# A change to a kernel

A Trainium2 kernel in raw Bass. Each change is traced through the code before it is run; then its result is given, and at the end why.

## The inputs

From the reference program:

~~~python
kernel_name = 'mk_decoder_preln_d2_seqx_r8_7d9336'
~~~

The reference program's inputs, by name, type and shape:

~~~text
x: float32 [4, 256, 256]
itok_BxS_13_99985: int32 [4, 256]
ctx_2048: float32 [4, 256, 256]
L0_attn_w_qkv: float32 [256, 768]
L0_attn_w_out: float32 [256, 256]
L0_attn_decay_param: float32 [16]
L0_ffn_W_up: float32 [1024, 256]
L0_ffn_b_up: float32 [1024]
L0_ffn_W_down: float32 [128, 1024]
L0_ffn_b_down: float32 [128]
L0_ffn_W_q: float32 [1024, 128]
L0_ffn_keys: float32 [8, 45, 2, 64]
L0_ffn_down_embed: float32 [2048, 128]
L0_ffn_up_embed: float32 [2048, 256]
L1_attn_conv_w: float32 [3, 256, 192]
L1_attn_conv_b: float32 [192]
L1_attn_wq: float32 [64, 8, 64]
L1_attn_bq: float32 [8, 64]
L1_attn_wk: float32 [64, 8, 64]
L1_attn_bk: float32 [8, 64]
L1_attn_wv: float32 [64, 8, 64]
L1_attn_bv: float32 [8, 64]
L1_attn_wo: float32 [8, 64, 64]
L1_attn_bo: float32 [64]
L1_attn_proj_w: float32 [64, 256]
L1_attn_proj_b: float32 [256]
L1_xattn_Wq: float32 [256, 256]
L1_xattn_bq: float32 [256]
L1_xattn_Wkv: float32 [256, 512]
L1_xattn_bkv: float32 [512]
L1_xattn_Wp: float32 [256, 256]
L1_xattn_bp: float32 [256]
L1_ffn_gate_w: float32 [16, 256]
L1_ffn_bias: float32 [16]
L1_ffn_shared_w1: float32 [176, 256]
L1_ffn_shared_w3: float32 [176, 256]
L1_ffn_shared_w2: float32 [256, 176]
L1_ffn_w1: float32 [16, 176, 256]
L1_ffn_w3: float32 [16, 176, 256]
L1_ffn_w2: float32 [16, 256, 176]
~~~

## The kernel

This version passes the check below. Parts that the changes do not touch are left out, as marked.

~~~python
from contextlib import ExitStack
import numpy as np
import concourse.bass as bass
from concourse import mybir
F32 = mybir.dt.float32
BF16 = mybir.dt.bfloat16
I32 = mybir.dt.int32
I16 = mybir.dt.int16
U32 = mybir.dt.uint32
ALU = mybir.AluOpType
ACT = mybir.ActivationFunctionType
AX = mybir.AxisListType
P = 128
B, T, D = 4, 256, 256
N = B * T
NT = N // P
DC = D // P
HALF = 512
# ... lines 19 to 25 left out
        self.engine, self.semaphore, self.count = engine, semaphore, 0
    def on(self, engine):
        self.engine = engine
        return self
    def step(self, instruction):
        self.count += 1
        instruction.then_inc(self.semaphore, 1)
        self.engine.wait_ge(self.semaphore, self.count)
# ... lines 34 to 38 left out
    def sem(name):
        return ctx.enter_context(nc.semaphore(prefix + name))
# ... lines 41 to 62 left out
def norm_statistics(nc, eng, sh, t):
# ... lines 64 to 70 left out
    if t == NT - 1:
# ... lines 72 to 74 left out
        nc.vector.tensor_scalar(ln.rstd[:, :], ln.mv[:, :, 1], LN_EPS, None, ALU.add).then_inc(ln.var_ready, 1)
def norm_vector(nc, eng, ln, x, chain):
    eng.wait_ge(ln.rstd_ready, ln.norms + 1)
    for t in range(NT):
        nc.vector.tensor_scalar(ln.xn[:, t, :], x[:, t, :], ln.mv[:, t, 0:1], ln.rstd[:, t:t + 1],
                                ALU.subtract, ALU.mult).then_inc(ln.normed, 1)
# ... lines 81 to 97 left out
        sb, ps, sem = scope(nc, ctx, "st_")
# ... lines 99 to 117 left out
def linear_attention(nc, sh, i):
    x, xT, ident, cw = sh.x, sh.xT, sh.ident, sh.cw
    with ExitStack() as ctx:
        sb, ps, sem = scope(nc, ctx, "a0_")
# ... lines 122 to 141 left out
        out_ready, out_added = sem("out_ready"), sem("out_added")
# ... lines 143 to 155 left out
        def _(pool):
# ... lines 157 to 174 left out
            for c in range(DC):
                pool.wait_ge(scanned, c + 1)
                nc.gpsimd.tensor_tensor(kv[:, c, :], q[:, c, :], run_kv[:, c, :], ALU.mult).then_inc(qkv_ready, 1)
            norm_pool(nc, pool, ln, ln.norms + 1)
        @block.tensor
        def _(pe):
# ... lines 181 to 193 left out
            def context(n):
                if n >= 2:
                    pe.wait_ge(cw.taken, n - 1)
                g, j = divmod(n, 3)
                for d in range(DC):
# ... lines 199 to 202 left out
                    else:
                        c, h = divmod(g, NH)
# ... lines 205 to 222 left out
            for t in range(NT):
                h, n = divmod(t, HALF // P)
# ... lines 225 to 233 left out
            for t in range(NT):
# ... lines 235 to 240 left out
                last.then_inc(out_ready, 1)
# ... lines 242 to 244 left out
        def _(act):
            norm_scalar(nc, act, ln, lambda t: xT[:, :, t * P:(t + 1) * P])
            act.wait_ge(loaded, 48)
            nc.scalar.activation(decay[:, :], decay[:, :], ACT.Exp, scale=-1.0).then_inc(decay_exp, 1)
# ... lines 249 to 258 left out
            def take_context(n):
                act.wait_ge(cw.made, n + 1)
                g, j = divmod(n, 3)
                if j < 2:
                    nc.scalar.copy(cw.k[:, 2 * g + j, :], ln.turned[:, n % 2, 0:D]).then_inc(cw.taken, 1)
                else:
                    c, h = divmod(g, NH)
                    nc.scalar.activation(cw.vT[:, c, h * HALF:(h + 1) * HALF], ln.turned[:, n % 2, :], ACT.Identity,
                                         bias=cw.b_v[:, c:c + 1]).then_inc(cw.taken, 1)
# ... lines 268 to 276 left out
        def _(dve):
# ... lines 278 to 285 left out
            nc.vector.tensor_scalar(ln.rstd[:, :], ln.mv[:, :, 1], LN_EPS, None, ALU.add).then_inc(ln.var_ready, 1)
            norm_vector(nc, dve, ln, x, chain)
            dve.wait_ge(decay_exp, 1)
            chain.step(nc.vector.tensor_scalar(decay[:, :], decay[:, :], 1.0, None, ALU.add))
            chain.step(nc.vector.reciprocal(decay[:, :], decay[:, :]))
            dve.wait_ge(consts, 5)
            for c in range(DC):
                last = nc.vector.tensor_scalar(gain[:, c, :], gain[:, c, :], decay[:, c:c + 1], None, ALU.mult)
            chain.step(last)
            n = 0
            for i, (c, kind, h) in enumerate(groups):
                at = slice(h * HALF, (h + 1) * HALF)
                if kind == VALUE:
                    dve.wait_ge(projected, i + 1)
                    dve.wait_ge(phi_done, n)
                    nc.vector.tensor_tensor(kv[:, c, at], proj[:, i % 4, :], k[:, c, at], ALU.mult).then_inc(kv_done, 1)
                    continue
                dve.wait_ge(phi_parts, n + 1)
                nc.vector.scalar_tensor_tensor((k if kind == KEY else q)[:, c, at], exps[:, n % 4, :], 1.0,
                                               relus[:, n % 4, :], ALU.min, ALU.add).then_inc(phi_done, 1)
                n += 1
                if kind == QUERY and h == NH - 1:
                    dve.wait_ge(kv_done, NH * (c + 1))
                    dve.wait_ge(phi_done, n)
                    nc.vector.tensor_tensor_scan(run_k[:, c, :], gain[:, c, :], k[:, c, :], 0.0, ALU.mult, ALU.add)
                    chain.step(nc.vector.tensor_tensor_scan(run_kv[:, c, :], gain[:, c, :], kv[:, c, :], 0.0,
                                                            ALU.mult, ALU.add))
                    dve.sem_inc(scanned, 1)
                    nc.vector.tensor_tensor(k[:, c, :], q[:, c, :], run_k[:, c, :], ALU.mult).then_inc(qk_ready, 1)
# ... lines 315 to 319 left out
            for h in range(NH):
                for c in range(DC):
                    at = slice(h * HALF, (h + 1) * HALF)
                    dve.wait_ge(spread_ready, h * DC + c + 1)
                    nc.vector.tensor_tensor(q[:, c, at], proj[:, h * DC + c, :], kv[:, c, at], ALU.mult).then_inc(heads_ready, 1)
            for t in range(NT):
                dve.wait_ge(out_ready, t + 1)
                nc.vector.tensor_tensor(x[:, t, :], x[:, t, :], out[:, t % 2, 0:D], ALU.add).then_inc(out_added, 1)
                dve.wait_ge(out_added, t + 1)
                norm_statistics(nc, dve, sh, t)
EXPERTS_T = 4
# ... lines 331 to 334 left out
def token_experts(nc, sh, i):
    x, xT, ident, ctxT = sh.x, sh.xT, sh.ident, sh.ctxT
    with ExitStack() as ctx:
        sb, ps, sem = scope(nc, ctx, "m0_")
# ... lines 339 to 341 left out
        own = sb("own", [P, EXPERTS_T, DC, N])
# ... lines 343 to 347 left out
        up_ready, silu_ready, hid_ready, out_ready, out_added = (
            sem("up_ready"), sem("silu_ready"), sem("hid_ready"), sem("out_ready"), sem("out_added"))
# ... lines 350 to 355 left out
        def _(pool):
            for e in range(EXPERTS_T):
                pool.wait_ge(masks_ready, e + 1)
                pool.wait_ge(ln.copied, ln.tiles + NT)
                for c in range(DC):
                    last = nc.gpsimd.tensor_tensor(own[:, e, c, :], xT[:, c, :], mask[:, e, :], ALU.mult)
# ... lines 362 to 364 left out
        def _(pe):
            norm_tensor(nc, pe, ln, ident)
            pe.wait_ge(loaded, 32)
            for i, (e, f, h) in enumerate(groups):
# ... lines 369 to 371 left out
                for d in range(DC):
                    last = nc.tensor.matmul(up[:, i % 4, :], ctxT[:, d, e * D + f * P:e * D + (f + 1) * P],
                                            own[:, e, d, h * HALF:(h + 1) * HALF], start=(d == 0), stop=(d == DC - 1))
                last.then_inc(up_ready, 1)
            pe.wait_ge(hid_ready, len(groups))
            for t in range(NT):
# ... lines 378 to 384 left out
                last.then_inc(out_ready, 1)
# ... lines 386 to 392 left out
        def _(dve):
# ... lines 394 to 397 left out
            for e in range(EXPERTS_T):
# ... lines 399 to 402 left out
                else:
                    chain.step(nc.vector.tensor_scalar(mask[:, e, :], idf[:, :], float(e * PER_EXPERT), None, ALU.is_ge))
                    nc.vector.scalar_tensor_tensor(mask[:, e, :], idf[:, :], float((e + 1) * PER_EXPERT), mask[:, e, :],
                                                   ALU.is_lt, ALU.mult).then_inc(masks_ready, 1)
            for i, (e, f, h) in enumerate(groups):
                at = slice(h * HALF, (h + 1) * HALF)
                dve.wait_ge(silu_ready, i + 1)
                nc.vector.tensor_tensor(hid[:, e, f, at], up[:, i % 4, :], hid[:, e, f, at], ALU.mult).then_inc(hid_ready, 1)
            for t in range(NT):
                dve.wait_ge(out_ready, t + 1)
                nc.vector.tensor_tensor(x[:, t, :], x[:, t, :], out[:, t % 2, 0:D], ALU.add).then_inc(out_added, 1)
                dve.wait_ge(out_added, t + 1)
                norm_statistics(nc, dve, sh, t)
HEADS_R = 8
# ... lines 417 to 427 left out
    sb, ps, sem = scope(nc, ctx, "r0_")
# ... lines 429 to 435 left out
    sb, ps, sem = scope(nc, ctx, "p0_")
# ... lines 437 to 448 left out
def private_state(nc, sh, r, i):
    x, xT, ident = sh.x, sh.xT, sh.ident
    with ExitStack() as ctx:
        sb, ps, sem = scope(nc, ctx, "r1_")
# ... lines 453 to 502 left out
        def _(act):
            norm_scalar(nc, act, ln, lambda t: xT[:, :, t * P:(t + 1) * P])
            act.wait_ge(loaded, PRIVATE_LOADS)
            for n, (c, h) in enumerate(groups):
                act.wait_ge(up_ready, n + 1)
                nc.scalar.activation(wide[:, c, h * HALF:(h + 1) * HALF], up[:, n % 4, :], ACT.Silu,
                                     bias=b_up[:, c:c + 1]).then_inc(silu_ready, 1)
        @block.vector
        def _(dve):
# ... lines 512 to 517 left out
            for h in range(NH):
                dve.wait_ge(low_ready, h + 1)
                nc.vector.tensor_scalar(r.hT[:, h * HALF:(h + 1) * HALF], low[:, h, :], b_down[:, 0:1], None,
                                        ALU.add).then_inc(done, 1)
def weigh_experts(nc, sh, r):
    x, ident = sh.x, sh.ident
    with ExitStack() as ctx:
        sb, ps, sem = scope(nc, ctx, "r2_")
# ... lines 526 to 546 left out
        scale = sb("scale", [P, 2, HEADS_R])
# ... lines 548 to 555 left out
        wT_copied, out_ready, out_added = sem("wT_copied"), sem("out_ready"), sem("out_added")
        def place(v):
            k, h = divmod(v, HEADS_R)
            t, f = divmod(k, 2)
# ... lines 560 to 569 left out
        def _(pool):
# ... lines 571 to 579 left out
            def pool_weigh(n):
                pool.wait_ge(picked, n + 1)
                at = w[:, n % RING, 0:COLS[1]]
                nc.gpsimd.tensor_tensor(at, products(n), at, ALU.mult).then_inc(pool_weighted, 1)
            below_best(0)
            for v in range(PARTS_R):
# ... lines 586 to 597 left out
                nc.gpsimd.tensor_tensor(pairs[:, v % MADE, :].rearrange("p (a b) -> p a b", b=KEYS),
                                        a.broadcast_to([P, ROWS, KEYS]), b.broadcast_to([P, ROWS, KEYS]),
                                        ALU.mult).then_inc(pairs_made, 1)
# ... lines 601 to 607 left out
        def _(pe):
            pe.wait_ge(r.loaded, 32)
            def projections(k):
                t, f = divmod(k, 2)
# ... lines 612 to 619 left out
            def output(t):
# ... lines 621 to 627 left out
                last.then_inc(out_ready, 1)
# ... lines 629 to 656 left out
        def _(act):
# ... lines 658 to 667 left out
            def silu(v):
# ... lines 669 to 673 left out
                nc.scalar.activation(w[:, v % RING, 0:COLS[f]], w[:, v % RING, 0:COLS[f]], ACT.Silu,
                                     scale=scale[:, t % 2, h:h + 1]).then_inc(silu_done, 1)
            def copy_sums(k):
                t, f = divmod(k, 2)
                act.wait_ge(summed, HEADS_R * (k + 1))
                if f == 0 and t >= 1:
                    act.wait_ge(out_ready, t)
# ... lines 681 to 701 left out
        def _(dve):
# ... lines 703 to 710 left out
            def best_pairs(t):
# ... lines 712 to 716 left out
                chain.step(nc.vector.tensor_tensor(grid[:, :, :].rearrange("p h (a b) -> p h a b", b=TOP), a, b, ALU.mult))
# ... lines 718 to 720 left out
                chain.step(nc.vector.tensor_reduce(scale[:, t % 2, :], kept[:, t % 2, :, :], AX.X, ALU.add))
                chain.step(nc.vector.reciprocal(scale[:, t % 2, :], scale[:, t % 2, :]))
            def flat(a, f):
                return a.rearrange("p a b -> p (a b)")[:, 0:COLS[f]]
            def pick(v):
# ... lines 726 to 738 left out
                nc.vector.scalar_tensor_tensor(to, products(v), kept[:, t % 2, h, TOP - 1:TOP],
                                               flat(z[:, :, :], f), ALU.is_ge, ALU.mult).then_inc(picked, 1)
            def weigh(v):
# ... lines 742 to 745 left out
                nc.vector.tensor_tensor(w[:, v % RING, 0:COLS[f]], products(v), flat(chosen[:, (v - pool_count(v)) % 2, :, :], f),
                                        ALU.mult).then_inc(weighted, 1)
            def residual(t):
                dve.wait_ge(out_ready, t + 1)
                nc.vector.tensor_tensor(x[:, t, :], x[:, t, :], head_sum[:, 0, 0:D], ALU.add).then_inc(out_added, 1)
# ... lines 751 to 778 left out
        sb, ps, sem = scope(nc, ctx, "b0_")
# ... lines 780 to 790 left out
def convolve(nc, sh, s, i):
    x, ident = sh.x, sh.ident
    with ExitStack() as ctx:
        sb, ps, sem = scope(nc, ctx, "b1_")
# ... lines 795 to 835 left out
        def _(pe):
# ... lines 837 to 840 left out
            for part, m in ((0, 2 * WIDTH), (1, WIDTH)):
                for h in range(NH):
                    for n in range(TAPS * DC):
                        j, d = divmod(n, DC)
# ... lines 845 to 850 left out
            for h in range(NH):
                pe.wait_ge(conv_taken, h + 1)
                for c in range(CB):
                    for which in range(2):
                        if n >= 2:
                            pe.wait_ge(heads_taken, n - 1)
                        at = slice(which * WIDTH, (which + 1) * WIDTH)
# ... lines 858 to 872 left out
        def _(dve):
# ... lines 874 to 876 left out
            for h in range(NH):
                dve.wait_ge(conv_ready, h + 1)
                nc.vector.tensor_scalar(qk[:, h * HALF:(h + 1) * HALF], acc[:, h, :], conv_b[:, 0:1], None,
                                        ALU.add).then_inc(conv_taken, 1)
            for h in range(NH):
                dve.wait_ge(conv_ready, NH + h + 1)
                nc.vector.tensor_scalar(v[0:WIDTH, h * HALF:(h + 1) * HALF], acc[0:WIDTH, 2 + h, :], conv_b[0:WIDTH, 1:2],
                                        None, ALU.add).then_inc(conv_taken, 1)
            n = 0
            for h in range(NH):
                for c in range(CB):
                    for dst, bias, scale in ((s.qh, b_q, HD_B ** -0.5), (s.kh, b_k, 1.0)):
                        dve.wait_ge(heads_ready, n + 1)
                        nc.vector.tensor_scalar(dst[:, c, h * HALF:(h + 1) * HALF], acc[:, 4 + n % 2, :], bias[:, c:c + 1],
                                                scale, ALU.add, ALU.mult).then_inc(heads_taken, 1)
                        n += 1
def attend_in_blocks(nc, sh, s):
    x, ident = sh.x, sh.ident
    with ExitStack() as ctx:
        sb, ps, sem = scope(nc, ctx, "b2_")
# ... lines 897 to 900 left out
        scores = ps("scores", [P, 2, 2, HALF])
# ... lines 902 to 905 left out
        scored, masked, shifted, exp_done, sum_ready, probs_ready = (
            sem("scored"), sem("masked"), sem("shifted"), sem("exp_done"), sem("sum_ready"), sem("probs_ready"))
        turned_ready, turned_copied, mixed_ready, mixed_copied = (
            sem("turned_ready"), sem("turned_copied"), sem("mixed_ready"), sem("mixed_copied"))
        joined_ready, joined_copied, out_ready, out_added = (
            sem("joined_ready"), sem("joined_copied"), sem("out_ready"), sem("out_added"))
        block = ctx.enter_context(nc.Block())
        @block.gpsimd
        def _(pool):
            nc.gpsimd.memset(joined[WIDTH:WIDTH + 1, :, :], 1.0).then_inc(ones_ready, 1)
            pool.wait_ge(ones_ready, 1)
            for t in range(NT):
                pool.wait_ge(sum_ready, t + 1)
                nc.gpsimd.tensor_tensor(p[:, t % 2, :, :], p[:, t % 2, :, :],
                                        row_sum[:, t % 2, :].rearrange("p (h o) -> p h o", o=1).broadcast_to([P, HEADS_B, P]),
                                        ALU.mult).then_inc(probs_ready, 1)
            norm_pool(nc, pool, sh.ln, sh.ln.norms + 1)
        @block.tensor
        def _(pe):
            def score(t):
                if t >= 2:
                    pe.wait_ge(masked, t - 1)
                for h in range(HEADS_B):
                    c, j = divmod(h, 2)
                    at = slice(j * HD_B, (j + 1) * HD_B)
                    last = nc.tensor.matmul(scores[:, t % 2, j, c * P:(c + 1) * P], s.qh[at, c, t * P:(t + 1) * P],
                                            s.kh[at, c, t * P:(t + 1) * P], start=True, stop=True)
                last.then_inc(scored, 1)
# ... lines 934 to 942 left out
            def mix(t):
# ... lines 944 to 946 left out
                for h in range(HEADS_B):
                    c, j = divmod(h, 2)
# ... lines 949 to 960 left out
            def project(t):
                pe.wait_ge(joined_copied, t + 1)
                nc.tensor.matmul(out[:, 0, 0:D], joined[:, t % 2, :], s.proj[:, :], start=True, stop=True).then_inc(out_ready, 1)
# ... lines 964 to 977 left out
        def _(act):
            def exps(t):
                act.wait_ge(shifted, t + 1)
                nc.scalar.activation(p[:, t % 2, :, :], p[:, t % 2, :, :], ACT.Exp).then_inc(exp_done, 1)
# ... lines 982 to 992 left out
        def _(dve):
            chain = sh.chain.on(dve)
            def prepare(t):
                dve.wait_ge(scored, t + 1)
                if t >= 2:
                    dve.wait_ge(turned_ready, t - 1)
                nc.vector.tensor_tensor(p[:, t % 2, :, :], scores[:, t % 2, :, :].rearrange("p j (c n) -> p (j c) n", n=P),
                                        s.mask[:, :].rearrange("p (o n) -> p o n", o=1).broadcast_to([P, HEADS_B, P]),
                                        ALU.add).then_inc(masked, 1)
                dve.wait_ge(masked, t + 1)
                chain.step(nc.vector.tensor_reduce(row_max[:, t % 2, :], p[:, t % 2, :, :], AX.X, ALU.max))
# ... lines 1004 to 1006 left out
            def sums(t):
                dve.wait_ge(exp_done, t + 1)
                chain.step(nc.vector.tensor_reduce(row_sum[:, t % 2, :], p[:, t % 2, :, :], AX.X, ALU.add))
                nc.vector.reciprocal(row_sum[:, t % 2, :], row_sum[:, t % 2, :]).then_inc(sum_ready, 1)
            def residual(t):
                dve.wait_ge(joined_ready, t + 1)
                nc.vector.tensor_scalar(joined[0:WIDTH, t % 2, :], out[0:WIDTH, 0, 0:P], s.b_o[:, 0:1], None,
                                        ALU.add).then_inc(joined_copied, 1)
                dve.wait_ge(out_ready, t + 1)
                nc.vector.tensor_tensor(x[:, t, :], x[:, t, :], out[:, 0, 0:D], ALU.add).then_inc(out_added, 1)
# ... lines 1017 to 1030 left out
HEADS_C = 16
HD_C = D // HEADS_C
# ... lines 1033 to 1036 left out
WC = HEADS_C * PARTS * HD_C // P
def head_rows(a, at):
    return a[:, at, :].rearrange("p t (h d) -> p (t h) d", d=HD_C)
def head_scales(nc, chain, a, at, scale, inverse):
    chain.step(nc.vector.tensor_reduce(scale[:, at, :].rearrange("p t h -> p (t h)"), head_rows(a, at), AX.X, ALU.max,
                                       apply_absolute_value=True))
    chain.step(nc.vector.tensor_scalar(scale[:, at, :], scale[:, at, :], 1.0 / LEVELS, SCALE_LEAST, ALU.mult, ALU.max))
    chain.step(nc.vector.reciprocal(inverse[:, at, :], scale[:, at, :]))
def by_head(a, at):
    tiles = at.stop - at.start
    return a[:, at, :].rearrange("p t (h o) -> p (t h) o", o=1).broadcast_to([P, tiles * HEADS_C, HD_C])
def quantise_context(nc, dve, chain, cw, kv):
# ... lines 1049 to 1051 left out
    for half in range(2):
        at = slice(half * NT // 2, (half + 1) * NT // 2)
        rows = head_rows(cw.k, at)
        chain.step(nc.vector.tensor_tensor(cw.k[:, at, :], cw.k[:, at, :], cw.b_k[:, :].rearrange("p (o d) -> p o d", o=1).broadcast_to([P, NT // 2, D]),
                                           ALU.add))
        head_scales(nc, chain, cw.k, at, cw.scale, cw.inverse)
        chain.step(nc.vector.tensor_tensor(rows, rows, by_head(cw.inverse, at), ALU.mult))
        chain.step(nc.vector.tensor_scalar(cw.k[:, at, :], cw.k[:, at, :], ROUND, ROUND, ALU.add, ALU.subtract))
        chain.step(nc.vector.tensor_scalar(cw.k[:, at, :], cw.k[:, at, :], LEVELS, -LEVELS, ALU.min, ALU.max))
        chain.step(nc.vector.tensor_tensor(rows, rows, by_head(cw.scale, at), ALU.mult))
        chain.step(nc.vector.tensor_copy(part(at, 0), rows))
        chain.step(nc.vector.tensor_tensor(rows, rows, part(at, 0), ALU.subtract))
        chain.step(nc.vector.tensor_copy(part(at, 1), rows))
        nc.vector.tensor_tensor(part(at, 2), rows, part(at, 1), ALU.subtract).then_inc(kv.split, 1)
    chain.step(nc.vector.tensor_reduce(kv.v_scale[:, :], cw.vT[:, :, :], AX.X, ALU.max, apply_absolute_value=True))
    chain.step(nc.vector.tensor_scalar(kv.v_scale[:, :], kv.v_scale[:, :], 1.0 / LEVELS, SCALE_LEAST, ALU.mult, ALU.max))
    chain.step(nc.vector.reciprocal(cw.v_inverse[:, :], kv.v_scale[:, :]))
    for c in range(DC):
        last = nc.vector.tensor_scalar(cw.vT[:, c, :], cw.vT[:, c, :], cw.v_inverse[:, c:c + 1], ROUND, ALU.mult, ALU.add)
    chain.step(last)
    chain.step(nc.vector.tensor_scalar(cw.vT[:, :, :], cw.vT[:, :, :], ROUND, None, ALU.subtract))
    nc.vector.tensor_scalar(kv.vTb[:, :, :], cw.vT[:, :, :], LEVELS, -LEVELS, ALU.min, ALU.max).then_inc(kv.rounded, 1)
def context_weights(nc, ctx, sh):
    sb, ps, sem = scope(nc, ctx, "cw_")
    cw = sh.cw = Buffers()
    cw.b_k, cw.b_v = sb("b_k", [P, D]), sb("b_v", [P, DC])
    cw.k, cw.vT = sb("k", [P, NT, D]), sb("vT", [P, DC, N])
    cw.scale, cw.inverse, cw.v_inverse = sb("scale", [P, NT, HEADS_C]), sb("inverse", [P, NT, HEADS_C]), sb("v_inverse", [P, DC])
    cw.loaded, cw.made, cw.taken = sem("loaded"), sem("made"), sem("taken")
def context_parts(nc, ctx, sh):
    sb, ps, sem = scope(nc, ctx, "kv_")
    kv = sh.kv = Buffers()
    kv.parts = sb("parts", [P, NT, HEADS_C, PARTS, HD_C], BF16)
    kv.vTb, kv.v_scale = sb("vTb", [P, DC, N], BF16), sb("v_scale", [P, DC])
    kv.zeroed, kv.split, kv.rounded = sem("zeroed"), sem("split"), sem("rounded")
CONTEXT_LOADS = 3 * 16
CONTEXT_ITEMS = NT + DC * NH
CONTEXT_FIRST = 9
def load_context(sp, sh, i):
    cw = sh.cw
    for dst, src in ((cw.w_kv[:, :, :], i["w_kv"]), (cw.b_k[:, :], i["b_kc"].broadcast_to([P, D])), (cw.b_v[:, :], i["b_v"])):
        sp.dma_start(dst, src).then_inc(cw.loaded, 16)
def cross_attention(nc, sh, i):
    with ExitStack() as ctx:
        sb, ps, sem = scope(nc, ctx, "c0_")
        s = Buffers()
        s.qT = sb("qT", [P, WC, N], BF16)
        s.kT = sb("kT", [P, WC, N], BF16)
        s.v = sb("v", [P, NT, D], BF16)
        s.q_scale = sb("q_scale", [P, NT, HEADS_C])
        s.v_scale = sh.kv.v_scale
        s.placed = sb("placed", [P, 2, WC, 2, P], BF16)
        s.q_placed, s.placed_zeroed = sem("q_placed"), sem("placed_zeroed")
        s.w_p = sb("w_p", [P, DC, D])
        s.b_p = sb("b_p", [1, D])
        s.ones = sb("ones", [1, P])
        quantise(nc, sh, s, i)
        attend(nc, sh, s)
def quantise(nc, sh, s, i):
    x, xT, ident, identb, kv = sh.x, sh.xT, sh.ident, sh.identb, sh.kv
    with ExitStack() as ctx:
        sb, ps, sem = scope(nc, ctx, "c1_")
        ln = norm_buffers(sb, ps, sh)
        w_q, b_q = sb("w_q", [P, DC, D]), sb("b_q", [P, D])
        q = sb("q", [P, NT, D])
        QT = 2
        KV = NT + 2
        q_inverse = sb("q_inverse", [P, NT, HEADS_C])
        row = ps("row", [P, 2, HALF])
        turnedb = ps("turnedb", [P, 2, 2 * HALF], BF16)
        loaded = sem("loaded")
        rows_ready, rows_taken, q_whole = sem("rows_ready"), sem("rows_taken"), sem("q_whole")
        turned_ready, turned_copied = sem("turned_ready"), sem("turned_copied")
        ones_ready = sem("ones_ready")
        loads = ((w_q[:, :, :], i["w_qc"]), (b_q[:, :], i["b_qc"].broadcast_to([P, D])), (s.w_p[:, :, :], i["w_p"]), (s.b_p[:, :], i["b_p"]))
        block = ctx.enter_context(nc.Block())
        @block.sync
        def _(sp):
            for dst, src in loads:
                sp.dma_start(dst, src).then_inc(loaded, 16)
            load_experts(sp, sh.ew, i)
            sp.wait_ge(loaded, 16 * len(loads))
        @block.gpsimd
        def _(pool):
            nc.gpsimd.memset(s.ones[:, :], 1.0).then_inc(ones_ready, 1)
            pool.wait_ge(ln.normed, ln.tiles + NT)
            for half in range(2):
                for own in range(2):
# ... lines 1140 to 1146 stand in the diff
        def _(pe):
            def turn(n):
                if n >= 2:
                    pe.wait_ge(turned_copied, n - 1)
                for c in range(WC):
                    if NT <= n < KV:
                        m, d = divmod(4 * DC * (n - NT) + c, DC)
                        block_in = kv.vTb[:, d, m * P:(m + 1) * P]
                    else:
                        t = n if n < NT else n - KV
                        block_in = kv.parts[:, t, 2 * c:2 * c + 2, :, :].rearrange("p h r d -> p (h r d)")
                    last = nc.tensor.transpose(turnedb[:, n % 2, c * P:(c + 1) * P], block_in, identb[:, :])
                last.then_inc(turned_ready, 1)
            def turn_x(t):
                pe.wait_ge(ln.normed, ln.tiles + t + 1)
                if t >= 2:
                    pe.wait_ge(ln.copied, ln.tiles + t - 1)
                for c in range(DC):
                    last = nc.tensor.transpose(ln.turned[:, t % 2, c * P:(c + 1) * P], ln.xn[:, t, c * P:(c + 1) * P], ident[:, :])
                last.then_inc(ln.turned_ready, 1)
            def project(t):
                pe.wait_ge(ln.copied, ln.tiles + t + 1)
                if t >= 2:
                    pe.wait_ge(rows_taken, t - 1)
                for c in range(DC):
                    last = nc.tensor.matmul(row[:, t % 2, 0:D], xT[:, c, t * P:(t + 1) * P], w_q[:, c, :],
                                            start=(c == 0), stop=(c == DC - 1))
                last.then_inc(rows_ready, 1)
            pe.wait_ge(kv.zeroed, 1)
            pe.wait_ge(kv.split, 2)
            pe.wait_ge(kv.rounded, 1)
            turn(0)
            turn(1)
            for t in range(NT):
                turn_x(t)
                turn(t + 2)
                if t == 1:
                    pe.wait_ge(loaded, 16 * len(loads))
                if t >= 1:
                    project(t - 1)
            project(NT - 1)
            for t in range(NT):
                pe.wait_ge(q_whole, t // QT + 1)
                turn(KV + t)
        @block.scalar
        def _(act):
            def copy(n):
                act.wait_ge(turned_ready, n + 1)
                src = turnedb[:, n % 2, :]
                if n < NT:
                    nc.scalar.copy(s.kT[:, :, n * P:(n + 1) * P], src.rearrange("p (c n) -> p c n", n=P)).then_inc(turned_copied, 1)
                elif n < KV:
                    m = 4 * (n - NT)
                    nc.scalar.copy(s.v[:, m:m + 4, :].rearrange("p m n -> p (m n)"), src).then_inc(turned_copied, 1)
                else:
                    t = n - KV
                    nc.scalar.copy(s.qT[:, :, t * P:(t + 1) * P], src.rearrange("p (c n) -> p c n", n=P)).then_inc(turned_copied, 1)
            def copy_x(t):
                act.wait_ge(ln.turned_ready, ln.tiles + t + 1)
                nc.scalar.copy(xT[:, :, t * P:(t + 1) * P], ln.turned[:, t % 2, 0:D].rearrange("p (c n) -> p c n", c=DC)).then_inc(ln.copied, 1)
            copy(0)
            for t in range(NT):
                copy_x(t)
                copy(t + 1)
            for n in range(NT + 1, KV + NT):
                copy(n)
        @block.vector
        def _(dve):
            chain = sh.chain.on(dve)
            norm_vector(nc, dve, ln, x, chain)
            dve.wait_ge(loaded, 16 * len(loads))
            chain.step(nc.vector.tensor_scalar(b_q[:, :], b_q[:, :], HD_C ** -0.5, None, ALU.mult))
            for g in range(NT // QT):
                at = slice(g * QT, (g + 1) * QT)
                for t in range(g * QT, (g + 1) * QT):
                    dve.wait_ge(rows_ready, t + 1)
                    nc.vector.scalar_tensor_tensor(q[:, t, :], row[:, t % 2, 0:D], HD_C ** -0.5, b_q[:, :],
                                                   ALU.mult, ALU.add).then_inc(rows_taken, 1)
                dve.wait_ge(rows_taken, (g + 1) * QT)
                head_scales(nc, chain, q, at, s.q_scale, q_inverse)
                chain.step(nc.vector.tensor_tensor(head_rows(q, at), head_rows(q, at), by_head(q_inverse, at), ALU.mult))
                chain.step(nc.vector.tensor_scalar(q[:, at, :], q[:, at, :], ROUND, ROUND, ALU.add, ALU.subtract))
                dve.wait_ge(turned_ready, at.stop)
                whole = kv.parts[:, at, :, :, :].rearrange("p t h r d -> p (t h) r d")
# ... lines 1231 to 1240 stand in the diff
        sb, ps, sem = scope(nc, ctx, "c2_")
        SCORED = 3
        RING = 4
        ROUNDED = 6
        TURNED = 12
        IN_FLIGHT = 6
# ... lines 1247 to 1253 stand in the diff
        probs = sb("probs", [P, RING, N], I16)
        rounded = sh.kv.parts[:, 0:ROUNDED, :, :, :].rearrange("p t h r d -> p t (h r d)")
        pT = sb("pT", [P, TURNED, NT, P], BF16)
        neg_max, bias = sb("neg_max", [P, NT, HEADS_C]), sb("bias", [P, NT, HEADS_C])
        row_sum = sb("row_sum", [P, NT, HEADS_C])
        placed, q_placed, placed_zeroed = s.placed, s.q_placed, s.placed_zeroed
        o, oT = sh.xT[:, 0, 0:D], sh.xT[:, 1, 0:D].rearrange("p (c n) -> p c n", c=DC)
# ... lines 1261 to 1267 stand in the diff
        def mixes_at(h):
            if h < HELD:
                return ()
            if h < 2 * HELD:
                return 2 * (h - HELD), 2 * (h - HELD) + 1
            return (h,)
        def turned_count(u):
            return 16 * (u // IN_FLIGHT + 1)
        block = ctx.enter_context(nc.Block())
        @block.sync
        def _(sp):
            for u in range(UNITS_C):
                sp.wait_ge(rounded_ready, u + 1)
                if u >= IN_FLIGHT:
                    sp.wait_ge(turned[u % IN_FLIGHT], turned_count(u - IN_FLIGHT))
                if u >= TURNED:
                    sp.wait_ge(mixed_ready, u - TURNED + 1)
# ... lines 1285 to 1302 stand in the diff
            def score(u):
                t, h = divmod(u, HEADS_C)
                if u >= SCORED:
                    pe.wait_ge(exp_done, u - SCORED + 1)
                if h == 0:
                    pe.wait_ge(q_placed, 2 * (t + 1))
                    pe.wait_ge(placed_zeroed, 4)
                for n in range(2):
                    last = nc.tensor.matmul(scores[:, u % SCORED, n, :], placed[:, t % 2, h // 2, h % 2, :],
                                            s.kT[:, h // 2, n * HALF:(n + 1) * HALF], start=True, stop=True)
                last.then_inc(scored, 1)
            def mix(u):
                t, h = divmod(u, HEADS_C)
                pe.wait_ge(turned[u % IN_FLIGHT], turned_count(u))
                if h == 0 and t >= 1:
                    pe.wait_ge(o_ready, t)
                for n in range(NT):
                    last = nc.tensor.matmul(mixed[:, 0, h * PAIR_C:(h + 1) * PAIR_C], pT[:, u % TURNED, n, :],
                                            s.v[:, n, h // 2 * PAIR_C:(h // 2 + 1) * PAIR_C], start=(n == 0), stop=(n == NT - 1))
                last.then_inc(mixed_ready, 1)
            def finish_a(t):
                pe.wait_ge(o_ready, t + 1)
                if t >= 1:
                    pe.wait_ge(out_added, t)
                for c in range(DC):
                    last = nc.tensor.transpose(tail[:, 0, c * P:(c + 1) * P], o[:, c * P:(c + 1) * P], ident[:, :])
                last.then_inc(oT_ready, 1)
            def finish_b(t):
                pe.wait_ge(oT_copied, t + 1)
                for c in range(DC):
                    nc.tensor.matmul(tail[:, 0, 0:D], oT[:, c, :], s.w_p[:, c, :], start=(c == 0), stop=False)
                nc.tensor.matmul(tail[:, 0, 0:D], s.ones[:, :], s.b_p[:, :], start=False, stop=True).then_inc(out_ready, 1)
            for u in range(UNITS_C + MIX_LAG):
                if u < UNITS_C:
                    score(u)
                if u >= MIX_LAG:
                    t, h = divmod(u - MIX_LAG, HEADS_C)
                    for m in mixes_at(h):
                        mix(t * HEADS_C + m)
                    if h == TURN_AT and t >= 1:
                        finish_a(t - 1)
                    if h == PROJECT_AT and t >= 1:
                        finish_b(t - 1)
            finish_a(NT - 1)
# ... lines 1347 to 1352 stand in the diff
                if u >= RING:
                    act.wait_ge(rounded_ready, u - RING + 1)
# ... lines 1355 to 1370 stand in the diff
                dve.wait_ge(mixed_ready, HEADS_C * (t + 1))
                if t >= 1:
                    dve.wait_ge(oT_ready, t)
                for own in range(2):
                    last = nc.vector.tensor_tensor(
                        o[:, :].rearrange("p (c two d) -> p c two d", two=2, d=HD_C)[:, :, own, :],
                        mixed[:, 0, :].rearrange("p (c four d) -> p c four d", four=4, d=HD_C)[:, :, 3 * own, :],
# ... lines 1378 to 1390 stand in the diff
                dve.wait_ge(out_added, t + 1)
                norm_statistics(nc, dve, sh, t)
            for u in range(UNITS_C):
                row_max(u)
                if u >= MIX_LAG + HEADS_C:
# ... lines 1396 to 1408 stand in the diff
INNER = 176
RANKS = EXPERTS + 1
PICKS = KEPT * NT
SORTED = KEPT * NT + EXPERTS
GROUP = 4
OUT_STORES = 4
FAR = INNER - P
EW_LOADS = 16 * (DC + 2)
def expert_near(nc, ctx, sh):
    sb, ps, sem = scope(nc, ctx, "en_")
    ew = sh.ew = Buffers()
    ew.w13 = [sb("w13_0", [P, RANKS * 2 * INNER])]
    ew.rows_in = nc.dram_tensor("sorted_rows", (SORTED * P, D), F32).ap()
    ew.rows_out = nc.dram_tensor("expert_rows", (SORTED * P, D), F32).ap()
    ew.loaded, ew.zeroed = sem("loaded"), sem("zeroed")
def load_expert_near(sp, ew, i, zeros):
    sp.dma_start(ew.w13[0][:, :], i["w13"][0]).then_inc(ew.loaded, 16)
    sp.dma_start(ew.rows_in.rearrange("(j p) d -> p j d", p=P), zeros.broadcast_to([P, SORTED, D])).then_inc(ew.zeroed, 16)
def expert_weights(nc, ctx, sh):
    sb, ps, sem = scope(nc, ctx, "ew_")
    ew = sh.ew
    ew.w13.append(sb("w13_1", [P, RANKS * 2 * INNER]))
    ew.w2 = [sb("w2_near", [P, RANKS, D]), sb("w2_far", [FAR, RANKS, D])]
def load_experts(sp, ew, i):
    sp.dma_start(ew.w13[1][:, :], i["w13"][1]).then_inc(ew.loaded, 16)
    sp.dma_start(ew.w2[0][:, :, :], i["w2_near"]).then_inc(ew.loaded, 16)
    sp.dma_start(ew.w2[1][:, :, :], i["w2_far"]).then_inc(ew.loaded, 16)
def routed_experts(nc, sh, i, out_dram, out_stored):
    with ExitStack() as ctx:
        sb, ps, sem = scope(nc, ctx, "e0_")
        s = Buffers()
        s.xn = sb("xn", [P, NT, D])
        s.place = sb("place", [P, PICKS], U32)
        s.weight = sb("weight", [P, KEPT, NT])
        s.tile_expert = sb("tile_expert", [P, SORTED], I32)
        s.gated = sb("gated", [P, 2, 2 * P])
        s.ready = sem("ready")
        route(nc, sh, s, i)
        mix_experts(nc, sh, s, out_dram, out_stored)
def route(nc, sh, s, i):
    x, xT, ident = sh.x, sh.xT, sh.ident
    with ExitStack() as ctx:
        sb, ps, sem = scope(nc, ctx, "e1_")
        ln = norm_buffers(sb, ps, sh)
        ln.xn = s.xn
        gate, bias = sb("gate", [P, DC, EXPERTS]), sb("bias", [P, EXPERTS])
        number, number_i = sb("number", [P, SORTED]), sb("number_i", [P, SORTED], I32)
        score, chosen = sb("score", [P, NT, EXPERTS]), sb("chosen", [P, NT, EXPERTS])
        best, at, atf = sb("best", [P, NT, 8]), sb("at", [P, NT, 8], U32), sb("atf", [P, NT, 8])
        picked = sb("picked", [P, PICKS, EXPERTS])
        pickedb = sb("pickedb", [P, PICKS, EXPERTS], BF16)
        ranked = sb("ranked", [P, PICKS, EXPERTS])
        total, placef = sb("total", [P, NT]), sb("placef", [P, PICKS])
        earlier, onesb = sb("earlier", [P, P], BF16), sb("onesb", [P, P], BF16)
        tiles, end, start = sb("tiles", [P, EXPERTS]), sb("end", [P, EXPERTS]), sb("start", [P, EXPERTS])
        before, ones = sb("before", [P, SORTED, EXPERTS]), sb("ones", [P, EXPERTS])
        expert = sb("expert", [P, SORTED])
        logits = ps("logits", [P, 1, HALF])
        rank = ps("rank", [P, 1, HALF])
        ranks = rank[:, 0, 0:(PICKS + 1) * EXPERTS].rearrange("p (j e) -> p j e", e=EXPERTS)
        loaded, consts = sem("loaded"), sem("consts")
        logits_ready, score_ready, picked_ready, rank_ready = (
            sem("logits_ready"), sem("score_ready"), sem("picked_ready"), sem("rank_ready"))
        block = ctx.enter_context(nc.Block())
        @block.sync
        def _(sp):
            sp.dma_start(gate[:, :, :], i["gate"]).then_inc(loaded, 16)
            sp.dma_start(bias[:, :], i["bias"].broadcast_to([P, EXPERTS])).then_inc(loaded, 16)
        @block.gpsimd
        def _(pool):
            nc.gpsimd.iota(number_i[:, :], [[1, SORTED]], base=0, channel_multiplier=0).then_inc(consts, 1)
            nc.gpsimd.memset(onesb[:, :], 1.0).then_inc(consts, 1)
            nc.gpsimd.memset(earlier[:, :], 1.0).then_inc(consts, 1)
            nc.gpsimd.memset(ones[:, :], 1.0).then_inc(consts, 1)
            nc.gpsimd.memset(s.gated[:, :, :], 0.0).then_inc(consts, 1)
            pool.wait_ge(consts, 5)
            nc.gpsimd.affine_select(out=earlier[:, :], in_=earlier[:, :], compare_op=ALU.is_gt, fill=0.0, base=0,
                                    pattern=[[1, P]], channel_multiplier=-1).then_inc(consts, 1)
            pool.wait_ge(consts, 6)
        @block.tensor
# ... lines 1489 to 1513 left out
        def _(dve):
# ... lines 1515 to 1520 left out
            chain.step(nc.vector.tensor_tensor(chosen[:, :, :], score[:, :, :],
                                               bias[:, :].rearrange("p (o e) -> p o e", o=1).broadcast_to([P, NT, EXPERTS]), ALU.add))
# ... lines 1523 to 1535 left out
            for k in range(KEPT):
                last = nc.vector.tensor_tensor(ranked[:, k * NT:(k + 1) * NT, :], picked[:, k * NT:(k + 1) * NT, :],
                                               score[:, :, :], ALU.mult)
            chain.step(last)
            chain.step(nc.vector.tensor_reduce(s.weight[:, :, :].rearrange("p k t -> p (k t)"), ranked[:, :, :], AX.X, ALU.add))
            chain.step(nc.vector.tensor_tensor(total[:, :], s.weight[:, 0, :], s.weight[:, 1, :], ALU.add))
            chain.step(nc.vector.reciprocal(total[:, :], total[:, :]))
            for k in range(KEPT):
                nc.vector.tensor_tensor(s.weight[:, k, :], s.weight[:, k, :], total[:, :], ALU.mult)
            dve.wait_ge(rank_ready, 1)
            chain.step(nc.vector.tensor_scalar(tiles[:, :], ranks[:, PICKS, :], 1.0 / P, (P - 1.0) / P - 0.5 + 0.25 / P,
                                               ALU.mult, ALU.add))
            chain.step(nc.vector.tensor_scalar(tiles[:, :], tiles[:, :], ROUND, ROUND, ALU.add, ALU.subtract))
            chain.step(nc.vector.tensor_tensor_scan(end[:, :], ones[:, :], tiles[:, :], 0.0, ALU.mult, ALU.add))
# ... lines 1550 to 1552 left out
            chain.step(nc.vector.scalar_tensor_tensor(ranked[:, :, :], start[:, :].rearrange("p (o e) -> p o e", o=1).broadcast_to([P, PICKS, EXPERTS]),
                                                      float(P), ranks[:, 0:PICKS, :], ALU.mult, ALU.add))
            chain.step(nc.vector.tensor_tensor(ranked[:, :, :], ranked[:, :, :], picked[:, :, :], ALU.mult))
            chain.step(nc.vector.tensor_reduce(placef[:, :], ranked[:, :, :], AX.X, ALU.add))
            nc.vector.tensor_copy(s.place[:, :], placef[:, :]).then_inc(s.ready, 1)
            chain.step(nc.vector.tensor_reduce(expert[:, :], before[:, :, :], AX.X, ALU.add))
            nc.vector.tensor_scalar(s.tile_expert[:, :], expert[:, :], EXPERTS - 1.0, None, ALU.min).then_inc(s.ready, 1)
def mix_experts(nc, sh, s, out_dram, out_stored):
    x, xT, ident, ew = sh.x, sh.xT, sh.ident, sh.ew
    with ExitStack() as ctx:
        sb, ps, sem = scope(nc, ctx, "e2_")
# ... lines 1564 to 1594 left out
        def _(sp):
# ... lines 1596 to 1605 left out
            for n in range(OUT_STORES):
                at = slice(n * NT // OUT_STORES, (n + 1) * NT // OUT_STORES)
# ... lines 1608 to 1681 left out
        def _(dve):
            def gate(u):
                dve.wait_ge(silu_ready, u + 1)
                nc.vector.tensor_tensor(s.gated[:, u % 2, 0:INNER], hidden[:, u % 2, INNER:2 * INNER],
                                        s.gated[:, u % 2, 0:INNER], ALU.mult).then_inc(gated_ready, 1)
# ... lines 1687 to 1692 left out
            def take(u):
                dve.wait_ge(y_ready, u + 1)
                if u < NT:
                    nc.vector.tensor_tensor(x[:, u, :], x[:, u, :], y[:, u % 2, 0:D], ALU.add).then_inc(y_taken, 1)
# ... lines 1697 to 1706 left out
            for t in range(NT):
                for k in range(KEPT):
# ... lines 1709 to 1711 left out
                    nc.vector.scalar_tensor_tensor(x[:, t, :], row[:, k * NT + t, :], s.weight[:, k, t:t + 1], x[:, t, :],
                                                   ALU.mult, ALU.add).then_inc(added, 1)
def decoder(nc, i, out):
    with ExitStack() as ctx:
        sb, ps, sem = scope(nc, ctx, "")
        stored = sem("stored")
        sh = Buffers()
        sh.chain = Chain(None, sem("vector_steps"))
# ... lines 1720 to 1747 left out
def layouts(g):
# ... lines 1749 to 1785 left out
    a["bias"] = np.asarray(g["L1_ffn_bias"]).reshape(1, EXPERTS)
# ... lines 1787 to 1805 left out
~~~

## The check

Each version is built for the chip and then run in the instruction-level simulator with its race detector on. The run must end, and the outputs must be finite and agree with the reference within bounds. A version can fail by a data race, a semaphore race, a deadlock, NaN or inf, wrong values, a read of memory that it has not written, or a refusal by the build. The simulator fills memory that was never written with NaN and refuses most reads of bytes that still belong to an earlier tile.

## Change 1, to the kernel above

~~~diff
--- before.py
+++ after.py
@@ -1140,7 +1140,8 @@
                     at = slice(own * P // 2, (own + 1) * P // 2)
                     nc.gpsimd.memset(s.placed[at, half, :, 1 - own, :], 0.0).then_inc(s.placed_zeroed, 1)
             pool.wait_ge(turned_copied, KV + 1)
-            place_queries(nc, s, 0)
+            for own in range(2):
+                place_queries(nc, s, 0, own)
             pool.wait_ge(s.placed_zeroed, 4)
             pool.wait_ge(s.q_placed, 2)
         @block.tensor
@@ -1231,10 +1232,9 @@
                 chain.step(nc.vector.tensor_scalar(whole[:, :, 0, :], head_rows(q, at), LEVELS, -LEVELS, ALU.min, ALU.max))
                 nc.vector.tensor_copy(whole[:, :, 1:PARTS - 1, :],
                                       whole[:, :, 0:1, :].broadcast_to([P, QT * HEADS_C, PARTS - 2, HD_C])).then_inc(q_whole, 1)
-def place_queries(nc, s, t):
-    for own in range(2):
-        at = slice(own * P // 2, (own + 1) * P // 2)
-        nc.gpsimd.tensor_copy(s.placed[at, t % 2, :, own, :], s.qT[at, :, t * P:(t + 1) * P]).then_inc(s.q_placed, 1)
+def place_queries(nc, s, t, own):
+    at = slice(own * P // 2, (own + 1) * P // 2)
+    nc.gpsimd.tensor_copy(s.placed[at, t % 2, :, own, :], s.qT[at, :, t * P:(t + 1) * P]).then_inc(s.q_placed, 1)
 def attend(nc, sh, s):
     x, ident = sh.x, sh.ident
     with ExitStack() as ctx:
@@ -1247,7 +1247,8 @@
         MIX_LAG = 8
         HELD = 2
         PAIR_C = 2 * HD_C
-        PLACE_AT = 4
+        PLACE_AT = (4, 6)
+        SHIFTED = 2
         TURN_AT, SCALE_AT, PROJECT_AT, ADD_AT = 4, 6, 9, 11
         LOG_LEVELS = float(np.log(LEVELS_P))
         UNITS_C = NT * HEADS_C
@@ -1261,7 +1262,8 @@
         scores = ps("scores", [P, SCORED, 2, HALF])
         mixed = ps("mixed", [P, 1, HALF])
         tail = ps("tail", [P, 1, HALF])
-        scored, bias_ready, exp_done, rounded_ready = sem("scored"), sem("bias_ready"), sem("exp_done"), sem("rounded_ready")
+        scored, max_ready, bias_ready = sem("scored"), sem("max_ready"), sem("bias_ready")
+        exp_done, rounded_ready = sem("exp_done"), sem("rounded_ready")
         turned = [sem("turned%d" % n) for n in range(IN_FLIGHT)]
         mixed_ready, o_ready, oT_ready, oT_copied, out_ready, out_added = (
             sem("mixed_ready"), sem("o_ready"), sem("oT_ready"), sem("oT_copied"), sem("out_ready"), sem("out_added"))
@@ -1285,18 +1287,29 @@
                 sp.dma_start_transpose(pT[:, u % TURNED, :, :], rounded[:, u % ROUNDED, :]).then_inc(turned[u % IN_FLIGHT], 16)
         @block.gpsimd
         def _(pool):
+            def shift(u):
+                t, h = divmod(u, HEADS_C)
+                pool.wait_ge(max_ready, u + 1)
+                nc.gpsimd.tensor_scalar(bias[:, t, h:h + 1], neg_max[:, t, h:h + 1], s.q_scale[:, t, h:h + 1], LOG_LEVELS,
+                                        ALU.mult, ALU.add).then_inc(bias_ready, 1)
+            for u in range(SHIFTED):
+                shift(u)
             for u in range(UNITS_C):
                 t, h = divmod(u, HEADS_C)
-                if h == PLACE_AT and t + 1 < NT:
-                    pool.wait_ge(rounded_ready, u)
+                if h in PLACE_AT and t + 1 < NT:
                     if t >= 1:
                         pool.wait_ge(scored, HEADS_C * t)
-                    place_queries(nc, s, t + 1)
-                    pool.wait_ge(q_placed, 2 * (t + 2))
+                    own = PLACE_AT.index(h)
+                    pool.wait_ge(rounded_ready, u)
+                    pool.wait_ge(bias_ready, u + SHIFTED)
+                    place_queries(nc, s, t + 1, own)
+                    pool.wait_ge(q_placed, 2 * (t + 1) + own + 1)
                 pool.wait_ge(exp_done, u + 1)
                 if u >= ROUNDED:
                     pool.wait_ge(turned[(u - ROUNDED) % IN_FLIGHT], turned_count(u - ROUNDED))
                 nc.gpsimd.tensor_copy(rounded[:, u % ROUNDED, :], probs[:, u % RING, :]).then_inc(rounded_ready, 1)
+                if u + SHIFTED < UNITS_C:
+                    shift(u + SHIFTED)
             norm_pool(nc, pool, sh.ln, sh.ln.norms + 1)
         @block.tensor
         def _(pe):
@@ -1347,6 +1360,13 @@
             finish_b(NT - 1)
         @block.scalar
         def _(act):
+            def scale_values(t):
+                act.wait_ge(oT_ready, t + 1)
+                if t >= 1:
+                    act.wait_ge(out_ready, t)
+                for c in range(DC):
+                    last = nc.scalar.activation(oT[:, c, :], tail[:, 0, c * P:(c + 1) * P], ACT.Copy, scale=s.v_scale[:, c:c + 1])
+                last.then_inc(oT_copied, 1)
             for u in range(UNITS_C):
                 t, h = divmod(u, HEADS_C)
                 act.wait_ge(bias_ready, u + 1)
@@ -1355,16 +1375,17 @@
                 nc.scalar.activation(probs[:, u % RING, :], scores[:, u % SCORED, :, :].rearrange("p a b -> p (a b)"), ACT.Exp,
                                      bias=bias[:, t, h:h + 1], scale=s.q_scale[:, t, h:h + 1],
                                      accum_out=row_sum[:, t, h:h + 1]).then_inc(exp_done, 1)
+                if u >= MIX_LAG + HEADS_C and (u - MIX_LAG) % HEADS_C == SCALE_AT:
+                    scale_values((u - MIX_LAG) // HEADS_C - 1)
+            scale_values(NT - 1)
         @block.vector
         def _(dve):
             chain = sh.chain.on(dve)
             def row_max(u):
                 t, h = divmod(u, HEADS_C)
                 dve.wait_ge(scored, u + 1)
-                chain.step(nc.vector.tensor_reduce(neg_max[:, t, h:h + 1], scores[:, u % SCORED, :, :].rearrange("p a b -> p (a b)"),
-                                                   AX.X, ALU.max, negate=True))
-                nc.vector.tensor_scalar(bias[:, t, h:h + 1], neg_max[:, t, h:h + 1], s.q_scale[:, t, h:h + 1], LOG_LEVELS,
-                                        ALU.mult, ALU.add).then_inc(bias_ready, 1)
+                nc.vector.tensor_reduce(neg_max[:, t, h:h + 1], scores[:, u % SCORED, :, :].rearrange("p a b -> p (a b)"),
+                                        AX.X, ALU.max, negate=True).then_inc(max_ready, 1)
             def normalise(t):
                 dve.wait_ge(exp_done, HEADS_C * (t + 1))
                 chain.step(nc.vector.reciprocal(row_sum[:, t, :], row_sum[:, t, :]))
@@ -1378,13 +1399,6 @@
                         row_sum[:, t, :].rearrange("p (c two o) -> p c two o", two=2, o=1)[:, :, own, :].broadcast_to([P, HEADS_C // 2, HD_C]),
                         ALU.mult)
                 last.then_inc(o_ready, 1)
-            def scale_values(t):
-                dve.wait_ge(oT_ready, t + 1)
-                if t >= 1:
-                    dve.wait_ge(out_ready, t)
-                for c in range(DC):
-                    last = nc.vector.tensor_scalar(oT[:, c, :], tail[:, 0, c * P:(c + 1) * P], s.v_scale[:, c:c + 1], None, ALU.mult)
-                last.then_inc(oT_copied, 1)
             def residual(t):
                 dve.wait_ge(out_ready, t + 1)
                 nc.vector.tensor_tensor(x[:, t, :], x[:, t, :], tail[:, 0, 0:D], ALU.add).then_inc(out_added, 1)
@@ -1396,13 +1410,10 @@
                     t, h = divmod(u - MIX_LAG, HEADS_C)
                     if h == 0:
                         normalise(t - 1)
-                    if h == SCALE_AT:
-                        scale_values(t - 1)
                     if h == ADD_AT:
                         residual(t - 1)
             residual(NT - 2)
             normalise(NT - 1)
-            scale_values(NT - 1)
             residual(NT - 1)
 EXPERTS = 16
 KEPT = 2
~~~

### Trace

1. The hunks, in order.
   - `place_queries` gains an `own` argument and does one half per call. It touches `s.placed`, `s.qT` and `q_placed`.
   - `PLACE_AT` becomes `(4, 6)`, and `SHIFTED = 2` is new.
   - Semaphore `max_ready` is new.
   - GpSimd gains `shift`, which writes `bias` and increments `bias_ready`. Placing is split over h = 4 and h = 6.
   - ScalarE gains `scale_values`, which reads `tail`, writes `oT` and increments `oT_copied`.
   - `row_max` on VectorE loses its `bias` instruction and its chain step, and increments `max_ready`.
   - VectorE loses `scale_values` and its three call sites.

2. Does the split placing keep the counts? In `quantise` the two calls give `q_placed` 2, and the wait is 2. In `attend` at t = 0, h = 4, `own` is 0 and the wait is `2 * (t + 1) + own + 1` = 3. At h = 6 it is 4. PE's first head of tile 1 waits `2 * (t + 1)` with t = 1, which is 4. At t = 6 the waits are 15 and 16, and tile 7 needs 16. Increments and waits agree.

3. Is the overwritten half of `placed` free? Tile t+1 uses slot (t+1) % 2, last read by the scores of tile t-1. `pool.wait_ge(scored, HEADS_C * t)` covers all of them, and it now runs before each half. For t = 0, slot 1 has no earlier score. Its zeroing is followed by `pool.wait_ge(s.placed_zeroed, 4)` in the earlier block, and it touches index 1 - own while the copy touches own. `s.qT` for all tiles was copied in `quantise`. This hunk holds.

4. Do the added waits ask for more than has been issued? At pool iteration u, two shifts ran before the loop and one after each iteration 0..u-1, so u + 2 have been issued. `pool.wait_ge(bias_ready, u + SHIFTED)` asks for exactly u + 2, at u = 4 for 6. `rounded_ready >= u` asks for the u copies already issued. Neither waits on a later instruction of its own queue.

5. Are the operands of `shift` legal and written? `bias`, `neg_max` and `s.q_scale` are all SBUF tensors from `sb`, fp32, with one column per partition, so GpSimd touches no PSUM. The scalars are one pointer and one immediate, as in the VectorE form. `neg_max` for unit u comes from `row_max(u)`, and `max_ready >= u + 1` is the count of exactly that reduction, since one engine does all the increments in order. `s.q_scale` was finished by chained steps in `quantise`. Shifts write distinct columns, and each Q7 core reads only its own partitions, so the warning in the Trainium skill's GPSIMD Engine Reference about consecutive Pool instructions has nothing to bite on: no shift reads what a preceding Pool instruction wrote.

6. Can the scores be overwritten before `row_max` has read them? PE's `score(u)` waits `exp_done >= u - 2`, that is exp(u-3). That exp waited `bias_ready >= u - 2`, whose shift waited for `row_max(u-3)`. The chain VectorE, GpSimd, ScalarE, PE covers the read. It also keeps the VectorE and ScalarE reads of one score bank apart, as the Trainium skill's PSUM page demands even for two reads.

7. Does moving the bias behind the rounding copy make a cycle? First trips: shifts 0 and 1 need scores 0 and 1, which have no exp wait. Exps 0 and 1 then run. Pool rounds unit 0 and shifts 2; score 2 also needs no exp. Score 3 needs exp 0, and shift 3 comes after rounding unit 1. Middle: exp(u) needs shift(u), after rounding u-2, which needs exp(u-2) and `turned` of u-8. That DMA needs `mixed_ready >= u - 19`, that is mix u-20. PE issues mix m at most 10 iterations after score m (m = 0 of a tile at h = 2, iteration m + 10), so mix u-20 is issued by iteration u-10, well before score u. ScalarE's wait for rounding u-4 precedes rounding u-2. Every edge goes to older work. Last: `u + SHIFTED < UNITS_C` stops after shift 127, so there are 128 shifts for 128 exps.

8. Could ScalarE block in `scale_values` for ever? The first call is at u = 30 (30 - 8 = 22 = 16 + 6), giving `scale_values(0)` after exp 30. It waits `oT_ready >= 1`, from `finish_a(0)` at PE iteration 28. PE reaches it with score 28, which needs exp 25, and with mixes up to unit 20, whose exps are done. `finish_a(0)` needs `o_ready` 1 from `normalise(0)` on VectorE at iteration 24, needing `mixed_ready` 16; mix 15 is at PE iteration 23. All of these are reachable with exps up to 30 issued. `finish_b(0)` comes at PE iteration 33, whose score needs exp 30, already issued before the block.

9. Middle and last trips: t = 1 is at u = 46 and also waits `out_ready >= 1`, from `finish_b(0)` at iteration 33, satisfied earlier. The last call in the loop is u = 126 for tile 6, with `finish_a(6)` at 124. After the loop comes `scale_values(7)`: `oT_ready` 8 needs `out_added` 7, from `residual(6)`, which needs `finish_b(6)` at iteration 129, after `scale_values(6)`. VectorE runs `residual(NT - 2)`, then `normalise(7)`, then `residual(7)`. Mixes of tile 7 end at iteration 135, before `finish_a(7)`. Eight calls give `oT_copied` 8. No cycle appears.

10. Are `tail` and `oT` still guarded by the new engine? ScalarE reads `tail` after `oT_ready`. PE writes it again only after `oT_copied >= t + 1`. VectorE reads it after `out_ready`, and `finish_a(t+1)` waits `out_added`. So the three engines alternate on that bank. `oT` is rewritten after `out_ready >= t`, when PE has finished reading it. The increment sits on the second of two ScalarE instructions, and the Trainium skill's PSUM page calls that queue strict FIFO, so the first half is covered. `o` is guarded by `oT_ready` in `normalise`, which did not change.

11. Is `ACT.Copy` with a pointer `scale` legal and correct? The Trainium skill's ScalarE page defines out = func(scale * in + bias), with scale allowed as a per-partition pointer, and a PSUM input is allowed. `s.v_scale[:, c:c + 1]` is a [P, 1] SBUF column, and the page has copy as filler in every table set. The tables page mentions special operand handling for Copy without spelling it out, so a small doubt stays.

12. Did VectorE lose an ordering it needed? The chain step only made `neg_max` visible to the removed `bias` instruction, and no later VectorE line reads `neg_max`. The `residual` wait on `out_ready` already implies `oT_copied`. `Chain` counts only its own steps, so dropping some leaves its count consistent.

13. Weighing: no race, cycle, unwritten read or changed arithmetic came out of the trace. The riskiest access is ScalarE's read of `tail` beside the PE and VectorE uses, closed by `pe.wait_ge(oT_copied, t + 1)` and `act.wait_ge(oT_ready, t + 1)`. The leftover risk is a builder rule on Copy or on the GpSimd operands. The version is expected to pass.

Verdict before the run: it passes the check (chance of passing: 86 in 100).

### Result

The version passed the check. It also gave the right result on a Trainium2 chip.

## Why change 1 passed

A near version failed with a data race:

~~~text
RaceCondition: Serialization hazard (Pool instruction with Q7 core 4 reading SBUF partitions 64-79 then Pool instruction with Q7 core 0 reading SBUF partitions 64-79): the earlier instruction is Pool instruction #230 and engine Pool is only synchronized with Pool instructions through #225 when the current instruction issues; two Q7 cores both reading, or both writing, the same 16 SBUF partitions at the same time can corrupt data and hang the Pool engine (seen on trn2 hardware). Make the Pool engine wait for the earlier instruction's completion before it issues the current one.
Earlier instruction:
[cut]
~~~

From that version to this one:

~~~diff
--- before.py
+++ after.py
@@ -1300,5 +1300,9 @@
                     if t >= 1:
                         pool.wait_ge(scored, HEADS_C * t)
-                    place_queries(nc, s, t + 1, PLACE_AT.index(h))
+                    own = PLACE_AT.index(h)
+                    pool.wait_ge(rounded_ready, u)
+                    pool.wait_ge(bias_ready, u + SHIFTED)
+                    place_queries(nc, s, t + 1, own)
+                    pool.wait_ge(q_placed, 2 * (t + 1) + own + 1)
                 pool.wait_ge(exp_done, u + 1)
                 if u >= ROUNDED:
~~~

The place most likely to break is the `own = 1` copy in `place_queries`. It starts at partition 64, so Q7 core 0 serves partitions 64-79. `shift` and the rounding copy start at partition 0, so core 4 serves them.

The message gives the rule: two Q7 cores must not both read, or both write, the same 16 partitions at once. Pool must wait for the earlier instruction's completion first.

The near version placed with neither `pool.wait_ge(rounded_ready, u)` nor `pool.wait_ge(bias_ready, u + SHIFTED)`. When it places at u = 6, its last `exp_done` wait is the one of iteration 5, which reaches back through exp 5 only to shift 5. Counted from there, the first-half copy, rounding 4, shift 6, rounding 5 and shift 7 follow. If shift 5 is #225, #230 is shift 7, so the likely pair is shift 7 and the copy.

The passing version waits for `rounded_ready` 6 and `bias_ready` 8, which is every rounding and shift issued so far. `pool.wait_ge(q_placed, 2 * (t + 1) + own + 1)` then finishes the copy before the next start-0 instruction. That this last wait is needed alone was not run.

The trace in hindsight. The forecast was right, but its reasons miss the real risk. Step 4 checked the added waits only for deadlock and never asked what they protect.

Step 5's "each Q7 core reads only its own partitions" is false as a general closing: core 4 reads 64-79 in a shift, and core 0 reads them in the `own = 1` copy. It asked only about stale reads, while the message names two cores reading.

Step 13's "The riskiest access is ScalarE's read of `tail`" is false: the near version failed on the copy starting at partition 64.

Step 1's "three call sites" is a miscount: the diff removes two calls of `scale_values` from VectorE, one in the loop and one after it. The recounted waits in steps 2, 6, 7, 8 and 9 hold. The result, on the chip too, settles step 11's doubt about `ACT.Copy` with a pointer scale.

To carry over. When Pool work over all 128 partitions is added beside a Pool instruction that starts at partition 64, map Q7 cores from each operand's start partition. Then check that completion waits on both sides cover every Pool instruction whose cores shift.
